# A change to a kernel

A Trainium2 kernel in Tile for eight cores. Each change is traced through the code before it is run; then its result is given, and at the end why.

## The inputs

From the reference program:

~~~python
kernel_name = 'mk_audio_tower_d1_tok_audfeat768_r4_790319'
~~~

The reference program's inputs, by name, type and shape, before any split over the cores:

~~~text
x: bfloat16 [64, 125, 192]
L0_tok_W_w: bfloat16 [192, 192]
L0_tok_W_b: bfloat16 [192]
L0_tok_b: bfloat16 [192]
L0_tok_V_w: bfloat16 [1, 192]
L0_tok_V_b: bfloat16 [1]
L0_tok_P_w: bfloat16 [192, 192]
L0_tok_P_b: bfloat16 [192]
L0_attn_w_q: bfloat16 [8, 192, 96]
L0_attn_w_k: bfloat16 [8, 192, 96]
L0_attn_w_v: bfloat16 [8, 192, 96]
L0_attn_w_o: bfloat16 [8, 96, 192]
L0_attn_rel_emb: bfloat16 [8, 199, 96, 1]
L0_ffn_gate_weight: bfloat16 [8, 192]
L0_ffn_gate_bias: bfloat16 [8]
L0_ffn_w1: bfloat16 [8, 128, 192]
L0_ffn_w2: bfloat16 [8, 192, 128]
L0_ffn_w3: bfloat16 [8, 128, 192]
L0_ffn_sw1: bfloat16 [128, 192]
L0_ffn_sw2: bfloat16 [192, 128]
L0_ffn_sw3: bfloat16 [128, 192]
~~~

## The kernel

This version passes the check below.

~~~python
import concourse.bass as bass
from concourse import mybir
from contextlib import ExitStack
BF = mybir.dt.bfloat16
F32 = mybir.dt.float32
HF = mybir.dt.float16
A = mybir.ActivationFunctionType
OP = mybir.AluOpType
X = mybir.AxisListType.X
NB = 8
S = 125
D = 192
H = 8
DH = 96
NP = 61
E = 8
T = NB * NP
HT = T // 2
SCALE = DH ** -0.5
AXES = ("core_a", "core_b", "hbm")
def input_shard_spec():
    spec = {"x": (AXES, None, None)}
    for n in ("L0_attn_w_q", "L0_attn_w_k", "L0_attn_w_v", "L0_attn_w_o", "L0_ffn_w1", "L0_ffn_w2", "L0_ffn_w3"):
        spec[n] = (AXES, None, None)
    return spec
def kernel(tc, ins, outs):
    nc = tc.nc
    V, S_, G, PE = nc.vector, nc.scalar, nc.gpsimd, nc.tensor
    group = [list(range(8))]
    ET = mybir.EngineType
    with ExitStack() as ctx:
        cst = ctx.enter_context(tc.tile_pool(name="cst", bufs=1))
        wrk = ctx.enter_context(tc.tile_pool(name="wrk", bufs=2))
        psp = ctx.enter_context(tc.tile_pool(name="psp", bufs=7, space=bass.MemoryType.PSUM))
        psa = ctx.enter_context(tc.tile_pool(name="psa", bufs=1, space=bass.MemoryType.PSUM))
        drm = ctx.enter_context(tc.tile_pool(name="drm", bufs=1, space=bass.MemoryType.DRAM))
        ctx.enter_context(tc.manual_schedule(engines={ET.PE, ET.Activation, ET.DVE, ET.Pool}))
        def mm():
            return psp.tile([128, 512], F32, name="mm")
        def tp(dt=BF):
            return psp.tile([128, 1024], dt, name="tp", tag="mm")
        def sb(shape, dt, name):
            return cst.tile(shape, dt, name=name)
        xr = sb([125, 2, 4, D], BF, "xr")
        xs = ins["x"].rearrange("b s d -> (b s) d").rearrange("(hf r j) d -> hf r j d", hf=2, j=4)
        wW = sb([96, 2, D], BF, "wW")
        rows = sb([8, D], BF, "rows")
        brow = sb([3, D], BF, "brow")
        w3_ = sb([96, 3, 2, DH], BF, "w3_")
        wo = sb([96, D], BF, "wo")
        wP = sb([96, 2, D], BF, "wP")
        w13 = sb([128, 2, 2, D], BF, "w13")
        w2 = sb([96, 2, 2, 128], BF, "w2")
        rel = sb([128, H, DH], BF, "rel")
        gb = sb([128, E], BF, "gb")
        nc.sync.dma_start(out=xr[0:112, 0], in_=xs[0, 0:112])
        nc.scalar.dma_start(out=xr[112:125, 0], in_=xs[0, 112:125])
        nc.sync.dma_start(out=xr[0:112, 1], in_=xs[1, 0:112])
        nc.sync.dma_start(out=brow[0:1, :], in_=ins["L0_tok_W_b"][None, :])
        nc.sync.dma_start(out=brow[1:2, :], in_=ins["L0_tok_b"][None, :])
        nc.sync.dma_start(out=brow[2:3, :], in_=ins["L0_tok_V_w"][:, :])
        nc.scalar.dma_start(out=wW[:], in_=ins["L0_tok_W_w"].rearrange("(c p) t -> p c t", c=2))
        tiny = sb([1, 2], F32, "tiny")
        V.memset(tiny[:], 0.0)
        S_.activation(tiny[:], tiny[:], A.Tanh)
        nc.scalar.dma_start(out=rel[:], in_=ins["L0_attn_rel_emb"][:, 36:164, :, :].rearrange("h r d o -> r h (d o)"))
        for i, n in enumerate(("L0_attn_w_q", "L0_attn_w_k", "L0_attn_w_v")):
            nc.sync.dma_start(out=w3_[:, i], in_=ins[n][0].rearrange("(c p) d -> p c d", c=2))
        nc.sync.dma_start(out=wo[:], in_=ins["L0_attn_w_o"][0])
        def moe_loads(k, eng):
            n = ("L0_ffn_w1", "L0_ffn_w3", "L0_ffn_w2") if k == 0 else ("L0_ffn_sw1", "L0_ffn_sw3", "L0_ffn_sw2")
            a, b, c = (ins[i][0] if k == 0 else ins[i][:, :] for i in n)
            eng.dma_start(out=w13[:, k, 0], in_=a)
            eng.dma_start(out=w13[:, k, 1], in_=b)
            eng.dma_start(out=w2[:, k], in_=c.rearrange("(c p) i -> p c i", c=2))
        moe_loads(0, nc.sync)
        nc.sync.dma_start(out=rows[:], in_=ins["L0_ffn_gate_weight"][:, :])
        ident = sb([128, 128], BF, "ident")
        idh = sb([128, 128], HF, "idh")
        maskT = sb([128, S], BF, "maskT")
        mhalf = sb([128, 4], F32, "mhalf")
        xTB = sb([128, 1000], BF, "xTB")
        PTB = sb([128, D], BF, "PTB")
        WTB = sb([128, D], BF, "WTB")
        xP = sb([S, NB, 194], HF, "xP")
        xPl = sb([S, NB, D], HF, "xPl")
        V.memset(ident[:], 0.0)
        wz = sb([128, 512], BF, "wz")
        V.memset(wz[:], 0.0)
        V.memset(WTB[64:128, :], 0.0)
        V.memset(PTB[64:128, :], 0.0)
        V.memset(maskT[:], 0.0)
        V.memset(xTB[64:128, :], 0.0)
        V.memset(xTB[64:65, :], 1.0)
        V.memset(mhalf[:], -0.5)
        V.memset(xP[:, :, 192:194], 1.0)
        G.dma_start(out=xr[112:125, 1], in_=xs[1, 112:125])
        G.dma_start(out=wP[:], in_=ins["L0_tok_P_w"].rearrange("(c p) t -> p c t", c=2))
        G.dma_start(out=PTB[64:65, :], in_=ins["L0_tok_P_b"][None, :])
        G.affine_select(out=ident[:], in_=ident[:], compare_op=OP.not_equal, fill=1.0, base=0,
                        pattern=[[-1, 128]], channel_multiplier=1)
        for q in (0, 64):
            m = maskT[q:q + 64, :]
            G.affine_select(out=m, in_=m, compare_op=OP.is_ge, fill=-1e30, base=0, pattern=[[1, S]], channel_multiplier=-2)
            G.affine_select(out=m, in_=m, compare_op=OP.is_ge, fill=-1e30, base=3, pattern=[[-1, S]], channel_multiplier=2)
        G.dma_start(out=gb[:], in_=ins["L0_ffn_gate_bias"][None, :].to_broadcast([128, E]))
        tA = sb([128, T], HF, "tA")
        tE = sb([128, T], HF, "tE")
        tO = sb([128, T], HF, "tO")
        t2A = sb([128, T], HF, "t2A")
        t2E = sb([128, T], HF, "t2E")
        t2O = sb([128, T], HF, "t2O")
        brev = sb([128, H, NP], HF, "brev")
        sel = sb([128, 128], BF, "sel")
        perm = sb([128, 2, 2, 122], HF, "perm")
        tri = sb([128, E, E], F32, "tri")
        gb2 = sb([128, E], F32, "gb2")
        Pm = [sb([128, H, 64], HF, f"Pm{i}") for i in range(4)]
        def pool_consts_a():
            G.memset(tE[64:128, :], 0.0)
            G.memset(tO[0:64, :], 0.0)
            G.memset(brev[:], 0.0)
            G.memset(sel[:], 0.0)
            for o in (0, 64):
                G.affine_select(out=sel[:, o:o + 61], in_=sel[:, o:o + 61], compare_op=OP.not_equal, fill=1.0,
                                base=-60, pattern=[[1, 61]], channel_multiplier=1)
            for q in Pm:
                G.memset(q[:, :, 61:64], 0.0)
        def pool_consts_b():
            G.memset(t2E[64:128, :], 0.0)
            G.memset(t2O[0:64, :], 0.0)
            G.memset(perm[:], 0.0)
            for i in range(2):
                v = perm[i * 64:i * 64 + 61]
                G.affine_select(out=v, in_=v, compare_op=OP.not_equal, fill=1.0, base=i * 61,
                                pattern=[[122, 2], [-1, 2], [-2, 122]], channel_multiplier=1)
            G.tensor_tensor(gb2[:], gb[:], gb[:], OP.add)
            G.memset(tri[:], 1.0)
            G.affine_select(out=tri[:], in_=tri[:], compare_op=OP.is_gt, fill=0.0, base=0,
                            pattern=[[1, E], [-1, E]], channel_multiplier=0)
        pool_consts_a()
        moe_loads(1, nc.gpsimd)
        def fill(n):
            w = psa.tile([128, 512], F32, name="warm", tag="acc")
            for i in range(n):
                PE.matmul(w[:], wz[:, 0:128], wz[:], start=True, stop=True)
        fill(6)
        smT = sb([128, 2, 8], BF, "smT")
        bias = sb([128, 2], F32, "bias")
        WTA = sb([128, D], BF, "WTA")
        PTA = sb([128, D], BF, "PTA")
        xTA = sb([128, 1000], BF, "xTA")
        def wtrans(src, tA_, tB_):
            t = tp()
            for c in range(2):
                PE.transpose(t[:, c * 96:c * 96 + 96], src[:, c, 0:128], ident[0:96, 0:96])
            for c in range(2):
                PE.transpose(t[0:64, 192 + c * 96:288 + c * 96], src[:, c, 128:192], ident[0:96, 0:96])
            V.tensor_copy(tA_[:], t[:, 0:192])
            V.tensor_copy(tB_[0:64, :], t[0:64, 192:384])
        def rtrans(src, n):
            t = tp()
            PE.transpose(t[:, 0:n], src[0:n, 0:128], ident[0:n, 0:n])
            PE.transpose(t[0:64, 16:16 + n], src[0:n, 128:192], ident[0:n, 0:n])
            PE.transpose(t[64:128, 16:16 + n], src[0:n, 128:192], ident[0:n, 0:n])
            return t
        for hf in range(2):
            ta = tp()
            tb = tp()
            cs_ = slice(hf * 500, hf * 500 + 500)
            for j in range(4):
                PE.transpose(ta[:, j * 126:j * 126 + S], xr[:, hf, j, 0:128], ident[0:S, 0:S])
            for j in range(4):
                PE.transpose(tb[0:64, j * 126:j * 126 + S], xr[:, hf, j, 128:192], ident[0:S, 0:S])
            V.tensor_copy(xTA[:, cs_].rearrange("p (r j) -> p j r", j=4),
                          ta[:, 0:504].rearrange("p (j r) -> p j r", j=4)[:, :, 0:S])
            dst, src = (xTB[0:64, cs_].rearrange("p (r j) -> p j r", j=4),
                        tb[0:64, 0:504].rearrange("p (j r) -> p j r", j=4)[:, :, 0:S])
            S_.copy(dst, src)
            if hf == 0:
                wtrans(wW, WTA, WTB)
        vrep = sb([128, 2, 64], BF, "vrep")
        t = rtrans(brow, 3)
        tv_ = t[:, 0:32].rearrange("p (a b) -> p a b", a=2)
        V.tensor_reduce(bias[:], tv_[:, :, 0:2], X, OP.add)
        V.tensor_copy(vrep[:], tv_[:, :, 2:3].to_broadcast([128, 2, 64]))
        def xproj(b2):
            p = mm()
            for i in range(2):
                c = slice((b2 * 2 + i) * S, (b2 * 2 + i) * S + S)
                PE.matmul(p[0:S, i * D:(i + 1) * D], xTA[:, c], PTA[:], start=True, stop=False)
                PE.matmul(p[0:S, i * D:(i + 1) * D], xTB[:, c], PTB[:], start=False, stop=True)
            bs, pv = slice(b2 * 2, b2 * 2 + 2), p[0:S, 0:2 * D].rearrange("p (a d) -> p a d", a=2)
            S_.copy(xP[:, bs, 0:192], pv)
            los[b2] = pv
        los = {}
        def xproj_lo(b2):
            bs = slice(b2 * 2, b2 * 2 + 2)
            V.tensor_tensor(xPl[:, bs, :], los[b2], xP[:, bs, 0:192], OP.subtract)
        ATA = sb([128, 1000], HF, "ATA")
        ATB = sb([128, 2, 250], HF, "ATB")
        def at(hf):
            cs_ = slice(hf * 500, hf * 500 + 500)
            p = mm()
            PE.matmul(p[:, 0:500], WTA[:, 0:128], xTA[:, cs_], start=True, stop=False)
            PE.matmul(p[:, 0:500], WTB[:, 0:128], xTB[:, cs_], start=False, stop=True)
            S_.activation(ATA[:, cs_], p[:, 0:500], A.Tanh, bias=bias[:, 0:1])
        def atB(hf):
            pB = mm()
            for w, xx, st in ((WTA, xTA, True), (WTB, xTB, False)):
                for i in range(2):
                    c = hf * 500 + i * 250
                    PE.matmul(pB[i * 64:i * 64 + 64, 0:250], w[:, 128:192], xx[:, c:c + 250], start=st, stop=not st)
            return pB
        def atB_act(hf, pB):
            S_.activation(ATB[:, hf, :], pB[:, 0:250], A.Tanh, bias=bias[:, 1:2])
        mineA = sb([128, 576], HF, "mineA")
        mineE = sb([128, 576], BF, "mineE")
        shW = sb([128, 576], BF, "shW")
        qkv = sb([96, 3, D], BF, "qkv")
        attnW = sb([128, H, 576], HF, "attnW")
        moeW = sb([128, E, 576], BF, "moeW")
        cc1 = tc.collective(replica_groups=group, shared_outs=[attnW[:], moeW[:]], sems=2)
        cc = cc1.__enter__()
        def headw():
            p = mm()
            PE.matmul(p[:, 0:192], qkv[:, 1, 0:128], qkv[:, 0, :], start=True, stop=True)
            PE.matmul(p[:, 192:384], qkv[:, 2, 0:128], wo[:], start=True, stop=True)
            p2 = mm()
            PE.matmul(p2[0:64, 0:192], qkv[:, 1, 128:192], qkv[:, 0, :], start=True, stop=True)
            PE.matmul(p2[64:128, 0:192], qkv[:, 2, 128:192], wo[:], start=True, stop=True)
            S_.copy(mineA[:, 0:384], p[:, 0:384])
            S_.copy(mineA[:, 384:576], p2[:, 0:192])
            i1 = cc.remote_dma_broadcast_einops(attnW[:], mineA[:], remote_sem=cc.sems[0], repeat="R p f -> S p R f")
            return i1
        def expw(k):
            t = tp()
            for i in range(2):
                PE.transpose(t[:, i * 128:i * 128 + 128], w13[:, k, i, 0:128], ident[:])
                PE.transpose(t[:, 384 + i * 96:480 + i * 96], w2[:, k, i, :], ident[0:96, 0:96])
            for i in range(2):
                PE.transpose(t[i * 64:i * 64 + 64, 256:384], w13[:, k, i, 128:192], ident[:])
            return t
        eb = sb([S, 2, 2, 128], HF, "eb")
        ebT = sb([128, 2, 2, S], HF, "ebT")
        bands = {}
        def band_mm(hf):
            pl = mm()
            bands[hf] = pl
            PE.matmul(pl[:, 0:250], ident[:], maskT[:, None, :].to_broadcast([128, 2, S]), start=True, stop=False)
            for i in range(2):
                c = hf * 500 + i * 250
                PE.matmul(pl[i * 64:i * 64 + 64, 0:250], vrep[:, 0, :], ATA[:, c:c + 250], start=False, stop=False)
            for i in range(2):
                r = slice(i * 64, i * 64 + 64)
                PE.matmul(pl[r, 0:250], vrep[r, 1, :], ATB[r, hf, :], start=False, stop=True)
        def band_max(hf):
            nm = wrk.tile([128, 2], F32, name="nm")
            V.tensor_reduce(nm[:], bands[hf][:, 0:250].rearrange("p (b t) -> p b t", b=2), X, OP.max, negate=True)
            return nm
        def band_ex(hf, nm):
            for j in range(2):
                S_.activation(ebT[:, hf, j, :], bands[hf][:, j * S:j * S + S], A.Exp, bias=nm[:, j:j + 1])
        def band2(hf):
            t = tp(HF)
            for j in range(2):
                PE.transpose(t[0:S, j * 128:j * 128 + 128], ebT[:, hf, j, :], idh[:])
            V.tensor_copy(eb[:, hf].rearrange("p j q -> p (j q)"), t[0:S, 0:256])
        def stats(src, n):
            st = wrk.tile([128, 6], F32, name="st", bufs=4)
            V.bn_stats(st[0:n], src)
            return st
        def layernorm(srcs, dsts, n, sts=None):
            mv = wrk.tile([128, 2, 2], F32, name="mv")
            sts = sts or [stats(srcs[g], n) for g in range(2)]
            for g in range(2):
                V.bn_aggr(mv[0:n, g, :], sts[g][0:n])
            ve = wrk.tile([128, 2], F32, name="ve")
            V.tensor_scalar(ve[0:n], mv[0:n, :, 1], 1e-5, None, OP.add)
            rs = wrk.tile([128, 2], F32, name="rs")
            G.tensor_tensor(rs[0:n], ve[0:n], mhalf[0:n, 0:2], OP.pow)
            yield
            for g in range(2):
                V.tensor_scalar(dsts[g], srcs[g], mv[0:n, g, 0:1], rs[0:n, g:g + 1], OP.subtract, OP.mult)
        h = sb([128, 4, D], F32, "h")
        hh = sb([128, 4, D], HF, "hh")
        hl = sb([128, 4, D], HF, "hl")
        xn = sb([128, 4, D], HF, "xn")
        u = sb([128, 12, T], HF, "u")
        Y = sb([128, 12, T], HF, "Y")
        h2 = sb([122, 4, D], F32, "h2")
        x2 = sb([122, 4, D], HF, "x2")
        def run(gen):
            for _ in gen:
                pass
        def tokens(f):
            gs_ = (2 * f, 2 * f + 1)
            ps, sts = [], []
            de = wrk.tile([128, 2], F32, name="de")
            rd = wrk.tile([128, 2], F32, name="rd")
            mv = wrk.tile([128, 2, 2], F32, name="mv1")
            for g in gs_:
                p = mm()
                for i in range(2):
                    b = g * 2 + i
                    w = eb[:, b // 4, b % 2, b % 4 // 2 * 64:b % 4 // 2 * 64 + 64]
                    PE.matmul(p[i * 64:i * 64 + 64, 0:193], w, xP[:, b, 0:193], start=True, stop=False)
                    PE.matmul(p[i * 64:i * 64 + 64, 0:192], w, xPl[:, b, :], start=False, stop=True)
                ps.append(p)
            yield
            for k in range(2):
                sts.append(stats(ps[k][:, 0:192], 128))
                V.tensor_copy(de[:, k:k + 1], ps[k][:, 192:193])
            for k in range(2):
                V.bn_aggr(mv[:, k, :], sts[k][:])
            ve = wrk.tile([128, 2], F32, name="ve1")
            V.scalar_tensor_tensor(ve[:], de[:], 1e-5, de[:], OP.mult, OP.mult)
            V.tensor_tensor(ve[:], ve[:], mv[:, :, 1], OP.add)
            rs = wrk.tile([128, 2], F32, name="rs1")
            G.tensor_tensor(rs[:], ve[:], mhalf[:, 0:2], OP.pow)
            V.reciprocal(rd[:], de[:])
            yield
            for k, g in enumerate(gs_):
                V.tensor_scalar(xn[:, g, :], ps[k][:, 0:192], mv[:, k, 0:1], rs[:, k:k + 1], OP.subtract, OP.mult)
            yield
            t = tp(HF)
            for k in range(2):
                g = 2 * f + k
                PE.transpose(t[:, k * 128:k * 128 + 128], xn[:, g, 0:128], idh[:])
            for k in range(2):
                g = 2 * f + k
                PE.transpose(t[0:64, 256 + k * 128:384 + k * 128], xn[:, g, 128:192], idh[:])
                PE.transpose(t[64:128, 256 + k * 128:384 + k * 128], xn[:, g, 128:192], idh[:])
            fs = slice(f * HT, f * HT + HT)
            tv = t[:, 0:512].rearrange("p (c b q) -> p c b q", c=2, b=4)
            V.tensor_copy(tA[:, fs].rearrange("p (b q) -> p b q", b=4), tv[:, 0, :, 0:61])
            V.tensor_copy(tE[0:64, fs].rearrange("p (b q) -> p b q", b=4), tv[0:64, 1, :, 0:61])
            V.tensor_copy(tO[64:128, fs].rearrange("p (b q) -> p b q", b=4), tv[64:128, 1, :, 0:61])
            for k, g in enumerate(gs_):
                S_.activation(h[:, g, :], ps[k][:, 0:192], A.Identity, scale=rd[:, k:k + 1])
        def hsplit(f):
            ff = slice(2 * f, 2 * f + 2)
            G.tensor_copy(hh[:, ff, :], h[:, ff, :])
            G.tensor_tensor(hl[:, ff, :], h[:, ff, :], hh[:, ff, :], OP.subtract)
        es = sb([128, H], F32, "es")
        esb = sb([128, H], HF, "esb")
        def posbias0(a, b):
            V.tensor_reduce(es[:, a:b], rel[:, a:b, :], X, OP.add)
            if b == H:
                V.tensor_scalar(esb[:], es[:], 1.0 / SCALE, None, OP.mult)
        def posbias1():
            t = tp(HF)
            PE.transpose(t[0:8, 0:128], esb[:], idh[:])
            est = sb([8, 128], HF, "est")
            S_.copy(est[:], t[0:8, 0:128])
            esd = drm.tile([8, 128], HF, name="esd")
            nc.sync.dma_start(out=esd[:], in_=est[:])
            base = esd[:, :]
            for i0, n in ((0, 48), (48, 13)):
                src = bass.AP(tensor=base.tensor, offset=base.offset + i0 + 3, ap=[[1, n], [128, H], [1, NP]])
                nc.sync.dma_start(out=brev[i0:i0 + n], in_=src)
        at(0)
        atB_act(0, atB(0))
        posbias0(0, 4)
        wtrans(wP, PTA, PTB)
        V.tensor_copy(idh[:], ident[:])
        at(1)
        posbias0(4, 8)
        band_mm(0)
        nm0 = band_max(0)
        band_ex(0, nm0)
        t = tp()
        for i in range(3):
            for c in range(2):
                PE.transpose(t[0:96, i * D + c * 96:i * D + c * 96 + 96], w3_[:, i, c, :], ident[0:96, 0:96])
        V.tensor_copy(qkv[:].rearrange("p a b -> p (a b)"), t[0:96, 0:576])
        xproj(0)
        xproj(1)
        pB1 = atB(1)
        band2(0)
        xproj_lo(0)
        xproj_lo(1)
        inc1 = headw()
        atB_act(1, pB1)
        t0, t1 = tokens(0), tokens(1)
        next(t0)
        xproj(2)
        xproj(3)
        band_mm(1)
        next(t0)
        te = [expw(0), expw(1)]
        S_.copy(mineE[:], te[0][:, 0:576])
        fill(1)
        next(t0)
        nm1 = band_max(1)
        band_ex(1, nm1)
        run(t0)
        posbias1()
        S_.copy(shW[:], te[1][:, 0:576])
        cc.wait_inc(cc.sems[0], inc1, acquire=[attnW[:]])
        VB = sb([128, 4, D], HF, "VB")
        aw = attnW[:].rearrange("p (a two) f -> p two a f", two=2)
        nc.sync.dma_start(out=VB[0:64], in_=aw[64:128, 0, :, 384:576])
        nc.sync.dma_start(out=VB[64:128], in_=aw[64:128, 1, :, 384:576])
        def uproj(f, jj, eng):
            fs = slice(f * HT, f * HT + HT)
            p = mm()
            for k in range(2):
                j = jj * 2 + k
                o = p[:, k * HT:k * HT + HT]
                if j < 8:
                    PE.matmul(o, attnW[:, j, 0:128], tA[:, fs], start=True, stop=False)
                    PE.matmul(o, attnW[:, j, 384:512], tE[:, fs], start=False, stop=True)
                else:
                    for c, (ws, tt) in enumerate((((128, 192), tA), ((512, 576), tE))):
                        for i in range(2):
                            hd = (j - 8) * 2 + i
                            PE.matmul(p[i * 64:i * 64 + 64, k * HT:k * HT + HT], attnW[:, hd, ws[0]:ws[1]], tt[:, fs],
                                      start=(c == 0), stop=(c == 1))
            ov, iv = u[:, jj * 2:jj * 2 + 2, fs], p[:, 0:T].rearrange("p (a t) -> p a t", a=2)
            if eng is None:
                V.tensor_copy(ov[:, 0], iv[:, 0])
                S_.copy(ov[:, 1], iv[:, 1])
            elif eng is V:
                V.tensor_copy(ov, iv)
            else:
                S_.copy(ov, iv)
        def sprod(g):
            p = mm()
            pv = p[:, 0:488]
            PE.matmul(pv, sel[:], brev[:].rearrange("p h k -> p (h k)"), start=True, stop=False)
            cbs = [slice((g * 2 + i) * 61, (g * 2 + i) * 61 + 61) for i in range(2)]
            for i in range(2):
                PE.matmul(p[i * 64:i * 64 + 61, 0:488], tA[:, cbs[i]], u[:, 0:8, cbs[i]], start=False, stop=False)
            for par, tt in ((0, tE), (1, tO)):
                for i in range(2):
                    ph = p[i * 64:i * 64 + 61, 0:488].rearrange("p (a two k) -> p two a k", two=2, k=61)
                    PE.matmul(ph[:, par], tt[:, cbs[i]], u[:, 8:12, cbs[i]], start=False, stop=(par == 1))
            return p
        def softmax(g, p):
            p3 = p[:, 0:488].rearrange("p (h k) -> p h k", h=H)
            mx = wrk.tile([128, H], BF, name="mx")
            V.tensor_reduce(mx[:], p3, X, OP.max, negate=True)
            return mx
        def expo(p, mx):
            PE.matmul(p[:, 0:488], ident[:], mx[:, :, None].to_broadcast([128, H, NP]), start=False, stop=True, skip_group_check=True)
            ex = wrk.tile([128, H, NP], HF, name="ex")
            S_.activation(ex[:], p[:, 0:488].rearrange("p (h k) -> p h k", h=H), A.Exp, scale=SCALE)
            return ex
        def softmax2(g, ex, eng=G):
            den = wrk.tile([128, H], F32, name="den")
            V.tensor_reduce(den[:], ex[:], X, OP.add)
            V.reciprocal(den[:], den[:])
            eng.tensor_tensor(Pm[g][:, :, 0:61], ex[:], den[:, :, None].to_broadcast([128, H, NP]), OP.mult)
        PTs = {}
        def ptrans(g):
            Pg = Pm[g]
            t = tp(HF)
            for hd in range(H):
                for i in range(2):
                    r = slice(i * 64, i * 64 + 64)
                    PE.transpose(t[r, hd * 64:hd * 64 + 64], Pg[r, hd, :], idh[r, r])
            PT = wrk.tile([128, H, 64], HF, name="PT")
            V.tensor_copy(PT[:].rearrange("p h q -> p (h q)"), t[:, 0:512])
            PTs[g] = PT
        def ypart(g):
            PT = PTs[g]
            pAs, pBs = [mm() for _ in range(2)], [mm() for _ in range(2)]
            rs = [slice(i * 64, i * 64 + 64) for i in range(2)]
            cbs = [slice((g * 2 + i) * 61, (g * 2 + i) * 61 + 61) for i in range(2)]
            for i in range(2):
                PE.matmul(pAs[i][:, 0:488], xn[rs[i], g, 0:128], PT[rs[i], :, 0:61], start=True, stop=True)
            for i in range(2):
                PTv = PT[rs[i]].rearrange("p (a two) q -> p two a q", two=2)
                for par in range(2):
                    PE.matmul(pBs[i][par * 64:par * 64 + 64, 0:HT], xn[rs[i], g, 128:192], PTv[:, par, :, 0:61],
                              start=True, stop=True)
            return pAs, pBs, cbs
        def yevA(y, sides=(0, 1)):
            for i in sides:
                S_.copy(Y[:, 0:8, y[2][i]], y[0][i][:, 0:488].rearrange("p (h q) -> p h q", h=8))
        def yevB(y, sides=(0, 1)):
            for i in sides:
                V.tensor_copy(Y[:, 8:12, y[2][i]], y[1][i][:, 0:HT].rearrange("p (h q) -> p h q", h=4))
        cwbs, cwhs, h2st = {}, {}, {}
        def oproj(f, cut):
            for tau in range(2):
                k = 2 * f + tau
                p = mm()
                o = p[0:122, 0:192]
                for gl in range(2):
                    for i, part in enumerate((hh, hl)):
                        PE.matmul(o, perm[:, gl, tau, :], part[:, 2 * f + gl, :], start=(gl + i == 0), stop=False)
                tok = slice(f * HT + tau, f * HT + HT, 2)
                for j in range(12):
                    rhs = attnW[:, j, 192:384] if j < 8 else VB[:, j - 8, :]
                    PE.matmul(o, Y[:, j, tok], rhs, start=False, stop=(j == 11))
                    if j == cut:
                        yield
                yield
                h2st[k] = stats(o, 122)
                S_.copy(h2[:, k, :], o)
                yield
        def norm2(f):
            yield from layernorm([h2[:, 2 * f + k, :] for k in range(2)], [x2[:, 2 * f + k, :] for k in range(2)], 122,
                                 [h2st[2 * f + k] for k in range(2)])
            yield
            fs = slice(f * HT, f * HT + HT)
            t = tp(HF)
            for k in range(2):
                g = 2 * f + k
                PE.transpose(t[:, k * 122:k * 122 + 122], x2[:, g, 0:128], idh[0:122, 0:122])
            for k in range(2):
                g = 2 * f + k
                PE.transpose(t[0:64, 256 + k * 122:378 + k * 122], x2[:, g, 128:192], idh[0:122, 0:122])
                PE.transpose(t[64:128, 256 + k * 122:378 + k * 122], x2[:, g, 128:192], idh[0:122, 0:122])
            V.tensor_copy(t2A[:, fs], t[:, 0:HT])
            V.tensor_copy(t2E[0:64, fs], t[0:64, 256:256 + HT])
            V.tensor_copy(t2O[64:128, fs], t[64:128, 256:256 + HT])
            yield
        def route(f, eng):
            pg = mm()
            for k in range(2):
                c = slice(f * HT + k * 122, f * HT + k * 122 + 122)
                PE.matmul(pg[0:122, k * 8:k * 8 + 8], t2A[:, c], smT[:, 0, 0:8], start=True, stop=False)
                PE.matmul(pg[0:122, k * 8:k * 8 + 8], t2E[:, c], smT[:, 1, 0:8], start=False, stop=True)
            cw = wrk.tile([122, 2, E + 1], F32, name="cw")
            G.memset(cw[:, :, E:E + 1], 1e-6)
            th = wrk.tile([122, 2, E], F32, name="th")
            S_.activation(th[:].rearrange("p g e -> p (g e)"), pg[0:122, 0:16], A.Tanh, scale=0.5)
            yield
            sv = wrk.tile([122, 2, E], F32, name="sv")
            V.tensor_tensor(sv[:], th[:], gb2[0:122, None, :].to_broadcast([122, 2, E]), OP.add)
            yield
            gs = wrk.tile([122, 2, 4], F32, name="gs")
            s2_ = sv[:].rearrange("p g (a two) -> p g a two", two=2)
            V.tensor_tensor(gs[:], s2_[:, :, :, 0], s2_[:, :, :, 1], OP.add)
            def pair(v, n):
                return v[:, :, None, :].to_broadcast([122, 2, n, n]), v[:, :, :, None].to_broadcast([122, 2, n, n])
            eq8 = wrk.tile([122, 2, E, E], F32, name="eq8")
            gt8 = wrk.tile([122, 2, E, E], F32, name="gt8")
            bt4 = wrk.tile([122, 2, 4, 8], F32, name="bt4")
            V.tensor_tensor(eq8[:], *pair(sv, E), OP.is_equal)
            yield
            V.tensor_tensor(bt4[:, :, :, 4:8], *pair(gs, 4), OP.is_equal)
            V.tensor_tensor(bt4[:, :, :, 0:4], *pair(gs, 4), OP.is_gt)
            yield
            V.tensor_tensor(bt4[:, :, :, 4:8], bt4[:, :, :, 4:8], tri[0:122, None, 0:4, 0:4].to_broadcast([122, 2, 4, 4]), OP.mult)
            V.tensor_tensor(gt8[:], *pair(sv, E), OP.is_gt)
            yield
            rk4 = wrk.tile([122, 2, 4], F32, name="rk4")
            V.tensor_reduce(rk4[:], bt4[:], X, OP.add)
            V.tensor_tensor(eq8[:], eq8[:], tri[0:122, None, :, :].to_broadcast([122, 2, E, E]), OP.mult)
            yield
            gon = wrk.tile([122, 2, E], F32, name="gon")
            V.tensor_scalar(gon[:].rearrange("p g (a two) -> p g a two", two=2), rk4[:, :, :, None].to_broadcast([122, 2, 4, 2]),
                            1.5, None, OP.is_lt)
            V.tensor_tensor(gt8[:], gt8[:], eq8[:], OP.add)
            yield
            sc = wrk.tile([122, 2, E], F32, name="sc")
            V.tensor_scalar(sc[:], th[:], 0.5, 0.5, OP.mult, OP.add)
            V.tensor_tensor(gt8[:], gt8[:], gon[:, :, None, :].to_broadcast([122, 2, E, E]), OP.mult)
            yield
            V.tensor_tensor(sc[:], sc[:], gon[:], OP.mult)
            rk8 = wrk.tile([122, 2, E], F32, name="rk8")
            V.tensor_reduce(rk8[:], gt8[:], X, OP.add)
            yield
            V.scalar_tensor_tensor(cw[:, :, 0:E], rk8[:], 1.5, sc[:], OP.is_lt, OP.mult)
            yield
            cs = wrk.tile([122, 2], F32, name="cs")
            V.tensor_reduce(cs[:], cw[:], X, OP.add)
            yield
            V.reciprocal(cs[:], cs[:])
            yield
            cwh = wrk.tile([122, 2, E], HF, name="cwh")
            V.tensor_tensor(cwh[:], cw[:, :, 0:E], cs[:, :, None].to_broadcast([122, 2, E]), OP.mult)
            cwhs[f] = cwh
        def spread(f, e0):
            if f not in cwbs:
                cwbs[f] = wrk.tile([128, E, HT], HF, name="cwb")
            p = mm()
            for k in range(2):
                for tau in range(2):
                    c0 = k * HT + tau * 122
                    PE.matmul(p[:, c0:c0 + 122], cwhs[f][:, tau, e0 + k:e0 + k + 1].to_broadcast([122, 128]),
                              idh[0:122, 0:122], start=True, stop=True)
            S_.copy(cwbs[f][:, e0:e0 + 2, :], p[:, 0:T].rearrange("p (a t) -> p a t", a=2))
        outv = outs[0].rearrange("b p d -> (b p) d").rearrange("(r f s t) d -> f s r (t d)", r=8, f=2, t=2)
        every = [sb([122, 8, 2 * D], BF, f"every{f}") for f in range(2)]
        def moe(f, grp):
            fs = slice(f * HT, f * HT + HT)
            accf = psa.tile([128, 512], F32, name="accf", tag="acc")
            acc = accf[0:122, 0:384].rearrange("p (a d) -> p a d", a=2)
            def first(es_):
                p1, p3 = mm(), mm()
                for k, e in enumerate(es_):
                    w = shW if e < 0 else moeW[:, e]
                    o1 = p1[:, k * HT:k * HT + HT]
                    o3 = p3[:, k * HT:k * HT + HT]
                    PE.matmul(o1, w[:, 0:128], t2A[:, fs], start=True, stop=False)
                    PE.matmul(o1, w[:, 256:384], t2E[:, fs], start=False, stop=True)
                    PE.matmul(o3, w[:, 128:256], t2A[:, fs], start=True, stop=False)
                    PE.matmul(o3, w[:, 256:384], t2O[:, fs], start=False, stop=True)
                n = len(es_)
                sl = wrk.tile([128, 2, HT], HF, name="sl", bufs=3)
                S_.activation(sl[:, 0:n], p1[:, 0:n * HT].rearrange("p (a t) -> p a t", a=n), A.Silu)
                return sl, p3
            def mid(es_, sl, p3, eng):
                n = len(es_)
                if es_[0] >= 0 and eng is not None:
                    sl2 = wrk.tile([128, 2, HT], HF, name="sl2", bufs=3)
                    eng.tensor_tensor(sl2[:, 0:n], sl[:, 0:n], cwbs[f][:, es_[0]:es_[0] + n, :], OP.mult)
                    sl = sl2
                ue = wrk.tile([128, 2, HT], HF, name="ue", bufs=3)
                if eng is None:
                    pc = wrk.tile([128, 2, HT], HF, name="pc")
                    V.tensor_tensor(pc[:, 0:n], p3[:, 0:n * HT].rearrange("p (a t) -> p a t", a=n), cwbs[f][:, es_[0]:es_[0] + n, :], OP.mult)
                    V.tensor_tensor(ue[:, 0:n], sl[:, 0:n], pc[:, 0:n], OP.mult)
                    return ue
                V.tensor_tensor(ue[:, 0:n], sl[:, 0:n], p3[:, 0:n * HT].rearrange("p (a t) -> p a t", a=n), OP.mult)
                return ue
            def last(es_, ue):
                for k, e in enumerate(es_):
                    w = shW if e < 0 else moeW[:, e]
                    for tau in range(2):
                        PE.matmul(acc[:, tau, :], ue[:, k, tau * 122:tau * 122 + 122], w[:, 384:576],
                                  start=(e == grp[0][0] and tau == 0), stop=(e == grp[-1][-1]), skip_group_check=True)
            st = {}
            def fin():
                o = sb([122, 2, D], BF, f"o{f}")
                V.tensor_tensor(o[:], acc[:], h2[:, 2 * f:2 * f + 2, :], OP.add)
                return o
            def do(what, i, eng=V):
                if what == "first":
                    st[i] = first(grp[i])
                elif what == "mid":
                    st[i] = mid(grp[i], *st[i], eng)
                else:
                    last(grp[i], st[i])
            return do, fin
        def step(gen):
            try:
                next(gen)
                return None
            except StopIteration as s:
                return (s.value,)
        def steps(gen, n):
            for _ in range(n):
                if step(gen) is not None:
                    break
        uproj(0, 0, S_)
        band2(1)
        uproj(0, 1, S_)
        xproj_lo(2)
        xproj_lo(3)
        t = rtrans(rows, 8)
        uproj(0, 2, S_)
        next(t1)
        next(t1)
        V.tensor_copy(smT[:], t[:, 0:32].rearrange("p (a b) -> p a b", a=2)[:, :, 0:8])
        uproj(0, 3, V)
        next(t1)
        uproj(0, 4, S_)
        uproj(0, 5, S_)
        run(t1)
        hsplit(0)
        inc2 = cc.remote_dma_broadcast_einops(moeW[:], mineE[:], remote_sem=cc.sems[1], repeat="R p f -> S p R f")
        cc.wait_inc(cc.sems[1], inc2, acquire=[moeW[:]])
        cc1.__exit__(None, None, None)
        s0 = sprod(0)
        s1 = sprod(1)
        sm0 = softmax(0, s0)
        ex0 = expo(s0, sm0)
        uproj(1, 0, S_)
        sm1 = softmax(1, s1)
        ex1 = expo(s1, sm1)
        softmax2(0, ex0)
        uproj(1, 4, S_)
        softmax2(1, ex1)
        pool_consts_b()
        hsplit(1)
        uproj(1, 1, V)
        uproj(1, 5, S_)
        ptrans(0)
        uproj(1, 2, S_)
        y0 = ypart(0)
        yevA(y0)
        ptrans(1)
        yevB(y0)
        uproj(1, 3, S_)
        y1 = ypart(1)
        s2 = sprod(2)
        yevA(y1)
        yevB(y1)
        sm2 = softmax(2, s2)
        s3 = sprod(3)
        ex2 = expo(s2, sm2)
        sm3 = softmax(3, s3)
        op0 = oproj(0, 3)
        next(op0)
        ex3 = expo(s3, sm3)
        S_.activation(tiny[:], tiny[:], A.Silu)
        softmax2(2, ex2)
        next(op0)
        softmax2(3, ex3, V)
        next(op0)
        next(op0)
        ptrans(2)
        run(op0)
        n0 = norm2(0)
        next(n0)
        y2 = ypart(2)
        yevA(y2)
        ptrans(3)
        next(n0)
        fill(2)
        y3 = ypart(3)
        yevA(y3)
        yevB(y2)
        run(n0)
        yevB(y3)
        op1 = oproj(1, 7)
        next(op1)
        r0 = route(0, V)
        next(r0)
        next(op1)
        steps(r0, 3)
        next(op1)
        next(op1)
        next(op1)
        pairs = [[0, 1], [2, 3], [4, 5], [6, 7]]
        m0, fin0 = moe(0, [[-1]] + pairs)
        m0("first", 0)
        m0("first", 1)
        m0("first", 2)
        steps(r0, 6)
        next(op1)
        steps(r0, 20)
        run(op1)
        n1 = norm2(1)
        next(n1)
        m0("mid", 0)
        spread(0, 0)
        m0("last", 0)
        spread(0, 2)
        next(n1)
        m0("mid", 1)
        spread(0, 4)
        run(n1)
        m0("first", 3)
        m0("mid", 2, G)
        r1 = route(1, V)
        next(r1)
        m0("last", 1)
        steps(r1, 4)
        spread(0, 6)
        m0("first", 4)
        m0("last", 2)
        m0("mid", 3, G)
        steps(r1, 5)
        m1, fin1 = moe(1, pairs + [[-1]])
        m1("first", 0)
        m0("last", 3)
        steps(r1, 20)
        m0("mid", 4, G)
        m1("first", 1)
        spread(1, 0)
        spread(1, 2)
        m0("last", 4)
        o0 = fin0()
        cc2 = tc.collective(replica_groups=group, shared_outs=[every[0][:], every[1][:]], sems=5)
        cc = cc2.__enter__()
        def send(f, o, parts, slots):
            return [cc.remote_dma_broadcast_einops(every[f][a:b], o[a:b].rearrange("p t d -> p (t d)"),
                                                   remote_sem=cc.sems[s], repeat="R p f -> S p R f")
                    for (a, b), s in zip(parts, slots)]
        def receive(f, parts, slots, incs):
            for (a, b), s, inc in zip(parts, slots, incs):
                cc.wait_inc(cc.sems[s], inc, acquire=[every[f][a:b]])
                while a < b:
                    n = (b - a) // 16 * 16 or b - a
                    nc.sync.dma_start(out=outv[f, a:a + n], in_=every[f][a:a + n])
                    a += n
        c0 = (((0, 64), (64, 122)), (0, 1))
        receive(0, *c0, send(0, o0, *c0))
        m1("mid", 0)
        m1("first", 2)
        spread(1, 4)
        spread(1, 6)
        m1("mid", 1, G)
        m1("last", 0)
        m1("first", 3)
        m1("last", 1)
        m1("mid", 2)
        m1("first", 4)
        m1("last", 2)
        m1("mid", 3, None)
        m1("mid", 4)
        m1("last", 3)
        m1("last", 4)
        o1 = fin1()
        c1 = (((0, 48), (48, 96), (96, 122)), (2, 3, 4))
        receive(1, *c1, send(1, o1, *c1))
        cc2.__exit__(None, None, None)
~~~

## The check

Each version is built for the chip and then run in the instruction-level simulator with its race detector on. The run must end, and the outputs must be finite and agree with the reference within bounds. A version can fail by a data race, a semaphore race, a deadlock, NaN or inf, wrong values, a read of memory that it has not written, or a refusal by the build. The simulator fills memory that was never written with NaN and refuses most reads of bytes that still belong to an earlier tile. Tile gives a tile its slot at its first write; tiles of one tag take their slots in the order in which the code first writes them, while other ready work may be reordered; a deadlock over slots is found when the kernel is built.

## Change 1, to the kernel above

~~~diff
--- before.py
+++ after.py
@@ -390,13 +390,14 @@
         next(t0)
         te = [expw(0), expw(1)]
         S_.copy(mineE[:], te[0][:, 0:576])
-        fill(1)
+        xproj_lo(2)
         next(t0)
+        xproj_lo(3)
+        S_.copy(shW[:], te[1][:, 0:576])
+        run(t0)
+        posbias1()
         nm1 = band_max(1)
         band_ex(1, nm1)
-        run(t0)
-        posbias1()
-        S_.copy(shW[:], te[1][:, 0:576])
         cc.wait_inc(cc.sems[0], inc1, acquire=[attnW[:]])
         VB = sb([128, 4, D], HF, "VB")
         aw = attnW[:].rearrange("p (a two) f -> p two a f", two=2)
@@ -649,13 +650,11 @@
                 if step(gen) is not None:
                     break
         uproj(0, 0, S_)
+        uproj(0, 1, S_)
+        t = rtrans(rows, 8)
+        next(t1)
+        uproj(0, 2, S_)
         band2(1)
-        uproj(0, 1, S_)
-        xproj_lo(2)
-        xproj_lo(3)
-        t = rtrans(rows, 8)
-        uproj(0, 2, S_)
-        next(t1)
         next(t1)
         V.tensor_copy(smT[:], t[:, 0:32].rearrange("p (a b) -> p a b", a=2)[:, :, 0:8])
         uproj(0, 3, V)
~~~

### Trace

1. The hunks, in order.
 - Hunk 1a removes `fill(1)` (one matmul into the psa `acc` bank) and puts `xproj_lo(2)` in its place. That reads a psp `mm` bank and `xP`, and writes `xPl[:, 4:6]`.
 - Hunk 1b puts `xproj_lo(3)` after the second-last `next(t0)`, and moves `shW`, `run(t0)` and `posbias1()` ahead of `band_max(1)`/`band_ex(1)`. It touches `xPl[:, 6:8]`, `shW`, psp banks, `brev`, `ebT[:, 1]`.
 - Hunk 2 moves `uproj(0, 1)`, `rtrans(rows, 8)`, the first `next(t1)` and `uproj(0, 2)` ahead of `band2(1)`. It drops the late `xproj_lo(2)`/`xproj_lo(3)`. It touches psp banks, `eb[:, 1]`, `xPl`, `attnW`, `rows`.

2. `fill(1)`: its result in `warm` is never read. The next `acc` tile is `accf`, whose first matmul has `start=True`, so no value or wait hangs on the removed matmul. This one closes.

3. Does the early `xproj_lo(2)` read data not yet made? `los[2]` and `xP[:, 4:6, 0:192]` come from `xproj(2)`, which is called before `band_mm(1)`. The same holds for `xproj(3)`. Both operands are written under those names. One input is PSUM and one is SBUF, on the Vector engine, which the PSUM page of the Trainium skill permits (at most one tensor input from PSUM). The subtraction is legal and ordered by the tile dependency.

4. Do seven psp slots suffice in hunk 1? At `te`, the live tiles are two from `tokens(0)`, two from `xproj`, one from `band_mm(1)` and two from `expw`: 7 of 7. The `mineE` copy frees one, `xproj_lo(2)` and `xproj_lo(3)` free two, and the `shW` copy frees one. Three remain, so the transpose tile in `run(t0)` makes four. After the `h` activations only the band tile stays. `posbias1` takes one more, and `band_ex(1)` then frees the band. No cycle arises.

5. `posbias1` reads `esb`, written by `posbias0(4, 8)` long before, and `idh`, copied earlier. `band_ex(1)` still follows `band_mm(1)`, which needs `ATB[:, 1]` from `atB_act(1, pB1)`, called earlier. `ebT[:, 1]` is therefore ready before `band2(1)` in either place.

6. Slots in hunk 2: `uproj` tiles are freed by their copies, `rtrans` keeps one until the `smT` copy, and `tokens(1)` takes two. With one tile for `uproj(0, 2)` and one for `band2(1)`, at most five are live. This fits.

7. What does the first `next(t1)` read? `t0, t1 = tokens(0), tokens(1)` only makes generators; no body line of `t1` has run by then. The first `next(t1)` runs to the first `yield`, so it issues the matmuls. For `f = 1`, `gs_ = (2, 3)`. First trip: g=2, i=0, b=4, giving `eb[:, 1, 0, 0:64]`. Next: b=5, `eb[:, 1, 1, 0:64]`. Then b=6, `eb[:, 1, 0, 64:128]`, and last b=7, `eb[:, 1, 1, 64:128]`. All lie in `eb[:, 1]`.

8. Who writes `eb[:, 1]`? The only writer of `eb` is `V.tensor_copy(eb[:, hf]...)` in `band2(hf)`. `band2(0)` covers index 0 alone, and no memset covers the rest. `band2(1)` stood before `uproj(0, 1)`; it now follows `next(t1)` and `uproj(0, 2)`.

9. Could dependency tracking restore the order? Dependencies follow the order in which accesses are written: here the matmul read comes first, so the later copy is a write after a read. PE is also under `manual_schedule`, so its order stays as written. The stationary operand `w` is thus read while `eb[:, 1]` holds bytes that nothing wrote. `eb` is a `cst` tile of its own name with `bufs=1`, so no earlier version of it supplies values.

10. The consequence would be NaN in `ps` for groups 2 and 3, then in `xn`, `h` and the second half of the output. The cause met first is the read itself, on every schedule.

11. Weighing: hunk 1 closes on slots, operands and writers. Hunk 2 carries one certain fault, the matmuls of `tokens(1)` consuming `eb[:, 1]` before `band2(1)` fills it. The forecast is a failure by reading never-written memory; its NaN would be the same fault seen later.

Verdict before the run: it reads memory that it has not written, or goes out of bounds (chance of passing: 3 in 100).

### Result

The version read memory that it had not written, or went out of bounds.

~~~text
concourse.bass_interp.WorkerFailure: Worker process crashed during simulation: 1 (exit code 1), 2 (exit code 1), 3 (exit code 1), 4 (exit code 1), 5 (exit code 1), 6 (exit code 1), 7 (exit code 1), 8 (exit code 1)
Worker 1 raised RuntimeError: Attempt to read data for sbuf tensor eb_271 (id: 57) accessed memory that's uninitialized
(The other workers' errors are in this exception's `raised`, and on stderr.)
~~~

## Trying a fix

Steps 7 to 9 found this fault: worker 1's `eb_271` (id 57) is the tile `eb`, whose half `eb[:, 1]` the moved `next(t1)` reads before `band2(1)` fills it. `band2(1)` must precede that read; placed directly before it, every other line keeps its new place.

~~~diff
--- before.py
+++ after.py
@@ -653,7 +653,7 @@
         uproj(0, 1, S_)
         t = rtrans(rows, 8)
+        band2(1)
         next(t1)
         uproj(0, 2, S_)
-        band2(1)
         next(t1)
         V.tensor_copy(smT[:], t[:, 0:32].rearrange("p (a b) -> p a b", a=2)[:, :, 0:8])
~~~

`band2(1)` copies all 256 columns into `eb[:, 1]` before the four matmul blocks of `tokens(1)` read them, and `ebT[:, 1]` comes from the earlier `band_ex(1)`. The remaining risk is a slot cycle: the `rows` transpose, the `band2(1)` tile, two token tiles and one `uproj` tile make at most five of seven, beside older `uproj` tiles whose copies wait for none of these. The early `xproj_lo` calls have their operands, so a second fault seems unlikely. Chance of passing: 95 in 100.

The patched version passed the check.

The pass confirms that nothing else in the failing version trips the check; the patched version was not run on a chip. The patch cures the fault: the read now follows the copy. It gives up only the placing of `band2(1)` behind `next(t1)` and `uproj(0, 2, S_)`; it still follows `uproj(0, 1, S_)` and `rtrans(rows, 8)`. Moving the first `next(t1)` down below `band2(1)` would mend it too, by the code.

## Why change 1 failed

Tile takes its dependencies from the order in which the code writes the accesses, so a read written ahead of the only write to its bytes gets no producer, and the later copy can only wait for that read. In the kernel before the change `band2(1)` stood before `uproj(0, 1, S_)`, ahead of any `next(t1)`.

A chip would be harmed: the code makes the matmuls use whatever `eb[:, 1]` holds, giving wrong tokens for the second half of each core's tokens (not run).

The trace in hindsight. The forecast was right for the right cause. Steps 7 to 9 decided it, and their indices hold when recounted. Step 10's NaN in `ps` was never reached, because the read itself was refused. The slot counts recount: seven at `te`, four with the transpose tile of `run(t0)`, five in the second hunk, beside older `uproj` tiles whose copies wait for none of these. Two steps have a false detail that did not change the verdict. Step 2 says that the next `acc` tile is `accf`; it is the `warm` tile of `fill(2)`, whose matmuls also have `start=True` and whose result is never read, so the conclusion stands. Step 1 says that `xproj_lo(3)` follows the second-last `next(t0)`; it follows the third and last one, with `run(t0)` as the only later advance of `t0`. The result bears out step 9: tracking did not restore the order. The patched version settles nothing about hunk 1 on a chip, but it keeps hunk 1 and passed the check.

To carry over. When a change moves a `next()` on a generator or the call that fills its operand, list what the generator's body reads up to the `yield` that the call reaches and check that each index range is written earlier in the code, since Tile orders accesses only as written.
